# A change to a kernel

A Trainium2 kernel in raw Bass. Each change is traced through the code before it is run; then its result is given, and at the end why.

## The inputs

The reference program's inputs, by name, type and shape:

~~~text
x: float32 [16, 128, 512]
ctx_2048: float32 [16, 128, 512]
L0_xattn_Wq: float32 [512, 128]
L0_xattn_Wkv: float32 [1024, 128]
L0_xattn_Wout: float32 [128, 512]
L0_xattn_bout: float32 [128]
L0_ffn_w_gate: float32 [2048, 512]
L0_ffn_w_up: float32 [2048, 512]
L0_ffn_w_down: float32 [512, 2048]
L1_xattn_Wq: float32 [128, 128]
L1_xattn_bq: float32 [128]
L1_xattn_Wk: float32 [128, 128]
L1_xattn_bk: float32 [128]
L1_xattn_Wv: float32 [128, 128]
L1_xattn_bv: float32 [128]
L1_xattn_Wo: float32 [128, 128]
L1_xattn_bo: float32 [128]
L1_ffn_gate_weight: float32 [32, 512]
L1_ffn_gate_up_proj: float32 [32, 384, 512]
L1_ffn_down_proj: float32 [32, 512, 192]
L1_ffn_similarity: float32 [32, 32]
~~~

## The kernel

This version passes the check below. Parts that the changes do not touch are left out, as marked.

~~~python
import concourse.bass as bass
from concourse import mybir
from contextlib import ExitStack
F32 = mybir.dt.float32
F16 = mybir.dt.float16
BF16 = mybir.dt.bfloat16
U32 = mybir.dt.uint32
I32 = mybir.dt.int32
ACT = mybir.ActivationFunctionType
ALU = mybir.AluOpType
AX = mybir.AxisListType
P = 128
B, S, D = 16, 128, 512
KD = D // P
# ... lines 15 to 17 left out
FF = 2048
NC_ = FF // P
E, TOPK, SEL = 32, 8, 4
SB = 3
CAP = SB * P
# ... lines 23 to 25 left out
Q_EPS = 1e-5
MAGIC = 12582912.0
WS = 64.0
# ... lines 29 to 31 left out
        last = nc.tensor.matmul(out, a, b, start=start and n == 0, stop=stop and n == len(pairs) - 1)
    return last
def layer_norm_scales(nc, tag, stats, mv, rstd):
    with ExitStack() as ctx:
        veps = ctx.enter_context(nc.sbuf_tensor(tag + "veps", [P, B], F32))
        root = ctx.enter_context(nc.sbuf_tensor(tag + "root", [P, B], F32))
        t = ctx.enter_context(nc.sbuf_tensor(tag + "newton", [P, B], F32))
        step = ctx.enter_context(nc.semaphore(tag + "ln_step"))
        rooted = ctx.enter_context(nc.semaphore(tag + "ln_rooted"))
        block = ctx.enter_context(nc.Block())
        @block.vector
        def _(dve):
            for b in range(B):
                dve.bn_aggr(mv[:, b, :], stats[:, b, :]).then_inc(step, 1)
            dve.wait_ge(step, B)
            dve.tensor_scalar(veps[:, :], mv[:, :, 1], LN_EPS, None, ALU.add).then_inc(step, 1)
            dve.wait_ge(rooted, 1)
            dve.reciprocal(rstd[:, :], root[:, :]).then_inc(step, 1)
            dve.wait_ge(step, B + 2)
            dve.tensor_tensor(t[:, :], rstd[:, :], rstd[:, :], ALU.mult).then_inc(step, 1)
            dve.wait_ge(step, B + 3)
            dve.tensor_tensor(t[:, :], t[:, :], veps[:, :], ALU.mult).then_inc(step, 1)
            dve.wait_ge(step, B + 4)
            dve.tensor_scalar(t[:, :], t[:, :], -0.5, 1.5, ALU.mult, ALU.add).then_inc(step, 1)
            dve.wait_ge(step, B + 5)
            dve.tensor_tensor(rstd[:, :], rstd[:, :], t[:, :], ALU.mult).then_inc(step, 1)
        @block.scalar
        def _(act):
            act.wait_ge(step, B + 1)
            act.activation(root[:, :], veps[:, :], ACT.Sqrt).then_inc(rooted, 1)
def split_weights(nc, tag, items):
    with ExitStack() as ctx:
        loaded = ctx.enter_context(nc.semaphore(tag + "w_loaded"))
        scaled = ctx.enter_context(nc.semaphore(tag + "w_scaled"))
        high = ctx.enter_context(nc.semaphore(tag + "w_high"))
        block = ctx.enter_context(nc.Block())
        @block.sync
        def _(sp):
            for src, raw, _, _ in items:
                sp.dma_start(raw, src).then_inc(loaded, 16)
            sp.wait_ge(loaded, 16 * len(items))
        @block.gpsimd
        def _(pool):
            pool.wait_ge(loaded, 16 * len(items))
            for _, raw, _, _ in items:
                pool.tensor_scalar(raw, raw, WS, None, ALU.mult).then_inc(scaled, 1)
        @block.scalar
        def _(act):
            for n, (_, raw, hi, _) in enumerate(items):
                act.wait_ge(scaled, n + 1)
                act.activation(hi, raw, ACT.Copy).then_inc(high, 1)
        @block.vector
        def _(dve):
            for n, (_, raw, hi, lo) in enumerate(items):
                dve.wait_ge(high, n + 1)
                dve.tensor_tensor(lo, raw, hi, ALU.subtract)
def prepare_attention(nc, tag, items, consts, ctx_load, pool_sets, vector_sets, stats, mv, rstd, x_in=None):
    with ExitStack() as ctx:
        sem = lambda n: ctx.enter_context(nc.semaphore(tag + n))
        veps, root, t = (ctx.enter_context(nc.sbuf_tensor(tag + n, [P, B], F32)) for n in ("veps", "root", "newton"))
        loaded, const_in, scaled, high = sem("w_loaded"), sem("consts_in"), sem("w_scaled"), sem("w_high")
        step, rooted, zeroed = sem("ln_step"), sem("ln_rooted"), sem("zeroed")
        x_loaded = [sem(f"x_loaded{q}") for q in range(4)] if x_in else []
        block = ctx.enter_context(nc.Block())
        @block.sync
        def _(sp):
            for src, raw, _, _ in items:
                sp.dma_start(raw, src).then_inc(loaded, 16)
            if x_in:
                x_d, x_all = x_in
                for q in range(4):
                    sp.dma_start(x_all[:, 4 * q:4 * q + 4, :], x_d[4 * q:4 * q + 4, :, :].rearrange("b p n -> p b n")).then_inc(x_loaded[q], 16)
            ctx_load(sp)
            for q in range(len(x_loaded)):
                sp.wait_ge(x_loaded[q], 16)
            sp.wait_ge(loaded, 16 * len(items))
        @block.gpsimd
        def _(pool):
            for place, value, _ in pool_sets[:2]:
                pool.memset(place, value).then_inc(zeroed, 1)
            pool.wait_ge(loaded, 16 * len(items))
            for _, raw, _, _ in items:
                pool.tensor_scalar(raw, raw, WS, None, ALU.mult).then_inc(scaled, 1)
            for place, value, _ in pool_sets[2:]:
                pool.memset(place, value).then_inc(zeroed, 1)
        @block.scalar
        def _(act):
            for place, src in consts:
                act.dma_start(place, src).then_inc(const_in, 16)
            if x_in:
                for n, (_, raw, hi, _) in enumerate(items):
                    act.wait_ge(scaled, n + 1)
                    act.activation(hi, raw, ACT.Copy).then_inc(high, 1)
            act.wait_ge(step, (2 * B if x_in else B) + 1)
            act.activation(root[:, :], veps[:, :], ACT.Sqrt).then_inc(rooted, 1)
            if not x_in:
                for n, (_, raw, hi, _) in enumerate(items):
                    act.wait_ge(scaled, n + 1)
                    act.activation(hi, raw, ACT.Copy).then_inc(high, 1)
            act.wait_ge(const_in, 16 * len(consts))
        @block.vector
        def _(dve):
            def lows():
# ... lines 135 to 149 left out
            dve.tensor_scalar(veps[:, :], mv[:, :, 1], LN_EPS, None, ALU.add).then_inc(step, 1)
# ... lines 151 to 153 left out
            dve.reciprocal(rstd[:, :], root[:, :]).then_inc(step, 1)
            dve.wait_ge(step, first + B + 2)
            dve.tensor_tensor(t[:, :], rstd[:, :], rstd[:, :], ALU.mult).then_inc(step, 1)
# ... lines 157 to 161 left out
            dve.tensor_tensor(rstd[:, :], rstd[:, :], t[:, :], ALU.mult).then_inc(step, 1)
# ... lines 163 to 167 left out
def clear(nc, semaphores):
    with nc.Block() as block:
        @block.gpsimd
        def _(pool):
            nc.clear_and_free_semaphores(semaphores)
# ... lines 173 to 176 left out
def need(eng, sem, count):
    if not isinstance(count, int) or count > 0:
        eng.wait_ge(sem, count)
# ... lines 180 to 185 left out
def over_batches(eng, turn):
    for q in range(2):
        turn((q, q))
    with eng.Fori(1, B // 2 - 1) as it:
        for q in range(2):
# ... lines 191 to 201 stand in the diff
    TILES = 12
    FIRST = 6
# ... lines 204 to 206 left out
    with ExitStack() as ctx:
        sb = lambda n, s, t: ctx.enter_context(nc.sbuf_tensor("a0_" + n, s, t))
        sem = lambda n: semaphores.append(nc.alloc_semaphore(name="a0_" + n)) or semaphores[-1]
        ps = lambda n, s: ctx.enter_context(nc.psum_tensor("a0_" + n, s, F32))
        wq_h, wq_l = sb("wq_h", [P, H * DH0], F16), sb("wq_l", [P, H * DH0], F16)
        wkv_h, wkv_l = sb("wkv_h", [P, 2 * H * DH0], F16), sb("wkv_l", [P, 2 * H * DH0], F16)
        wo = sb("wo", [P, KD, P], F32)
# ... lines 214 to 221 stand in the diff
        ch, cl = sb("ch", [P, D], F16), sb("cl", [P, D], F16)
        negmax = sb("negmax", [P, 2, 2, KD], F32)
# ... lines 224 to 230 stand in the diff
        heads_out = sb("heads_out", [P, 2, KD, D], F32)
        sums_d = nc.dram_tensor("a0_dram_sums", (HG, D), F32, kind="Internal").ap()
        inverse_d = nc.dram_tensor("a0_dram_inverse", (HG, D), F32, kind="Internal").ap()
        ps_max, ps_st, ps_o = ps("ps_max", [P, 2, D]), ps("ps_st", [P, 2, D]), ps("ps_o", [P, 2, D])
        ps_misc, ps_tr = ps("ps_misc", [P, D]), ps("ps_tr", [P, D])
        (ctx_loaded, normed, in_high, inputs_split, projected, evac_high, lows, v_out, max_scores, maxed, tposed, maxrow, rows_in, scores, exped,
         weighted, kept, added, summed, sums_kept, sums_out, compact_in, recip, inverse_out, inverse_in, normalised, out_proj, residual) = (
# ... lines 238 to 243 stand in the diff
        prepare_attention(
# ... lines 245 to 257 stand in the diff
        def _(sp):
            def load_context(n):
                need(sp, inputs_split, n)
                sp.dma_start(ctx_in[:, :], d["ctx"][n, :, :]).then_inc(ctx_loaded, 16)
            def place_maxima(v):
                sp.wait_ge(maxrow, v + 1)
                need(sp, scores, KD * (v - ROWS + 1))
                for i in range(2):
                    at = DH0 * i
                    sp.dma_start(row[at:at + 1, v % ROWS, :], max_rows[KD * i:KD * i + KD, v % 2, :]).then_inc(rows_in, 16)
            def compact_sums(g):
                sp.wait_ge(sums_kept, g + 1)
                need(sp, compact_in, 16 * g)
                for hh in range(HG):
                    at = P // HG * hh
                    sp.dma_start(sums_d[hh:hh + 1, :], sums[at:at + 1, :]).then_inc(sums_out, 16)
# ... lines 274 to 276 left out
            def spread_inverse(g):
                sp.wait_ge(recip, g + 1)
                need(sp, inverse_in, 16 * HG * g)
                sp.dma_start(inverse_d[:, :].rearrange("h (p n) -> (h p) n", n=N16), compact[:, :]).then_inc(inverse_out, 16)
                sp.wait_ge(inverse_out, 16 * (g + 1))
# ... lines 282 to 292 stand in the diff
                    compact_sums(g)
                if s % 8 == 7 and g >= 0:
                    spread_inverse(g)
                if s % STEPS == 15 and s // STEPS + 3 < B:
                    load_context(s // STEPS + 3)
            compact_sums(GROUPS - 1)
# ... lines 299 to 304 stand in the diff
            def split_inputs(n):
                need(pool, in_high, n + 1)
                need(pool, projected, TILES * n)
                pool.tensor_tensor(xl[:, :], xn[:, :], xh[:, :], ALU.subtract)
                pool.tensor_tensor(cl[:, :], ctx_in[:, :], ch[:, :], ALU.subtract).then_inc(inputs_split, 1)
            def add_up(s):
                v, j = s // KD, s % KD
# ... lines 312 to 320 stand in the diff
                    first = total
                pool.tensor_tensor(total, first, probs[:, s % RING, :, :], ALU.add).then_inc(added, 1)
# ... lines 323 to 330 left out
            for s in range(T):
# ... lines 332 to 334 left out
                if s % STEPS == 13 and s // STEPS + 2 < B:
                    split_inputs(s // STEPS + 2)
# ... lines 337 to 339 left out
        def _(pe):
            def project(n, t, bank):
# ... lines 342 to 350 left out
                block_products(nc, bank, pairs, True, True).then_inc(projected, 1)
            def max_products(i):
                n, u, t = i // STEPS, i % STEPS // KD, i % KD
                need(pe, maxed, i)
# ... lines 355 to 361 stand in the diff
                pe.wait_ge(maxed, KD * v + KD)
                need(pe, maxrow, v)
                need(pe, sums_kept, (v - 2) // 2)
                nc.tensor.transpose(ps_tr[0:2 * KD, 0:P], negmax[:, v % 2, :, :].rearrange("p i t -> p (i t)"), ident32[:, :]).then_inc(tposed, 1)
            def score_products(s):
                n, u, j, v = s // STEPS, s % STEPS // KD, s % KD, s // KD
                need(pe, exped, s)
# ... lines 369 to 376 stand in the diff
                last.then_inc(scores, 1)
            def weigh_values(s):
                n, u, j, v = s // STEPS, s % STEPS // KD, s % KD, s // KD
# ... lines 380 to 383 left out
                for half, rows in enumerate(HALVES):
                    h = 2 * u + half
                    last = nc.tensor.matmul(ps_o[rows, v % 2, :], values[:, n % 2, j, DH0 * h:DH0 * h + DH0], probs[:, s % RING, half, :],
                                            start=j == 0, stop=j == KD - 1)
                last.then_inc(weighted, 1)
            def sum_up(g):
                pe.wait_ge(added, 6 * g + 6)
                pe.wait_ge(maxrow, min(2 * g + 4, KD * B))
# ... lines 392 to 404 stand in the diff
                project(0, t, first_bank(t))
            for i in range(KD):
# ... lines 407 to 411 left out
            for s in range(T):
                n, r = s // STEPS, s % STEPS
# ... lines 414 to 426 left out
                if r >= TILES and n > 0:
# ... lines 428 to 430 left out
                        else:
                            pe.wait_ge(residual, n - 1)
# ... lines 433 to 438 stand in the diff
            for k in range(KD):
                project_out(B - 1, k)
        @block.scalar
        def _(act):
# ... lines 443 to 450 stand in the diff
            def input_highs(n):
                need(act, normed, n + 1)
                need(act, ctx_loaded, 16 * n + 16)
                need(act, projected, TILES * n)
                act.activation(xh[:, :], xn[:, :], ACT.Copy)
                act.activation(ch[:, :], ctx_in[:, :], ACT.Copy).then_inc(in_high, 1)
            def exponential(s):
                act.wait_ge(scores, s + 1)
                if s >= RING:
                    act.wait_ge(weighted, s - RING + 1)
                    act.wait_ge(added, added_by(s - RING))
                act.activation(probs[:, s % RING, :, :], ps_st[:, :, :], ACT.Exp).then_inc(exped, 1)
            def take_out(v):
                act.wait_ge(weighted, KD * v + KD)
                need(act, out_proj, v // KD - 1)
                act.activation(heads_out[:, v // KD % 2, v % KD, :], ps_o[:, v % 2, :], ACT.Copy).then_inc(kept, 1)
            def keep_sums(g):
# ... lines 468 to 473 stand in the diff
            input_highs(1)
            for s in range(T):
                n, r = s // STEPS, s % STEPS
# ... lines 477 to 480 left out
                    take_out(s // KD - 1)
                if r < TILES and n + 1 < B:
# ... lines 483 to 488 stand in the diff
        def _(dve):
            def norm(n):
                need(dve, inputs_split, n)
# ... lines 492 to 499 stand in the diff
                if i % KD == 0:
                    need(dve, tposed, v - 1)
                dve.tensor_reduce(negmax[:, v % 2, :, i % KD], ps_max[:, :, :], AX.X, ALU.max, negate=True).then_inc(maxed, 1)
            def keep_rows(v):
                dve.wait_ge(tposed, v + 1)
                need(dve, rows_in, 32 * (v - 1))
                dve.tensor_scalar(max_rows[:, v % 2, :], ps_tr[0:2 * KD, 0:P], 1 / WS, None, ALU.mult).then_inc(maxrow, 1)
            def invert(g):
                dve.wait_ge(compact_in, 16 * (g + 1))
                dve.reciprocal(compact[:, :], compact[:, :]).then_inc(recip, 1)
            def add_residual(n):
                dve.wait_ge(out_proj, n + 1)
                xb = x_all[:, n, :]
# ... lines 513 to 518 stand in the diff
            norm(1)
            for i in range(AHEAD):
# ... lines 521 to 523 left out
            for s in range(T):
                n, r = s // STEPS, s % STEPS
# ... lines 526 to 532 left out
                    maxima(s + AHEAD)
                if s % 8 == 7 and s > 8:
# ... lines 535 to 593 stand in the diff
    AHEAD = 24
    HG = 4
    MR = 96
    M = 2 * DH1
# ... lines 598 to 602 left out
    with ExitStack() as ctx:
        sb = lambda n, s, t: ctx.enter_context(nc.sbuf_tensor("a1_" + n, s, t))
        sem = lambda n: semaphores.append(nc.alloc_semaphore(name="a1_" + n)) or semaphores[-1]
        ps = lambda n, s: ctx.enter_context(nc.psum_tensor("a1_" + n, s, F32))
        w_h, w_l = sb("w_h", [P, 5, P], F16), sb("w_l", [P, 5, P], F16)
        w_raw = sb("w_raw", [P, 5, P], F32)
# ... lines 609 to 614 left out
        qk_h, qk_l = sb("qk_h", [P, 2, D], F16), sb("qk_l", [P, 2, D], F16)
# ... lines 616 to 630 left out
        ps_max, ps_st, ps_o = ps("ps_max", [P, 2, D]), ps("ps_st", [P, 2, D]), ps("ps_o", [P, 2, D])
        ps_misc, ps_tr = ps("ps_misc", [P, D]), ps("ps_tr", [P, D])
        (ctx_loaded, bias_set, normed, in_high, inputs_split, projected, rot_step, rotated, evac_high, lows, ring_set, ones_set,
         max_scores, maxed, tposed, maxrow, rows_in, scores, exped, v_sum, weighted, kept, sums_out, compact_in, recip, inverse_out, inverse_in,
         normalised, out_proj, residual) = (sem(n) for n in (
# ... lines 636 to 650 left out
        block = ctx.enter_context(nc.Block())
# ... lines 652 to 654 left out
        def _(sp):
# ... lines 656 to 672 left out
            def store_sums(g):
                sp.wait_ge(kept, g + 1)
                need(sp, compact_in, 16 * (g - 1))
                for hh in range(HG):
                    at = M * hh + DH1
# ... lines 678 to 767 left out
        def _(pe):
# ... lines 769 to 779 left out
            def max_product(i):
                n, g, t, hh = i // STEPS, i // 16, i % 16 // HG, i % HG
# ... lines 782 to 796 left out
            def score_product(s):
                n, g, j, hh = s // STEPS, s // 16, s % 16 // HG, s % HG
# ... lines 799 to 901 left out
        def _(dve):
# ... lines 903 to 916 left out
            def maxima(i):
# ... lines 918 to 921 left out
                at = KD * (i % HG) + i % 16 // HG
# ... lines 923 to 931 left out
            def invert(g):
                dve.wait_ge(compact_in, 16 * (g + 1))
                dve.reciprocal(compact[:, g % 2, :], compact[:, g % 2, :]).then_inc(recip, 1)
# ... lines 935 to 941 left out
            dve.tensor_scalar(vecs[:, 0:4], vecs[:, 0:4], WS, None, ALU.mult).then_inc(bias_set, 1)
            dve.tensor_scalar(bv[:, :], bv[:, :], WS, None, ALU.mult).then_inc(bias_set, 1)
# ... lines 944 to 954 left out
            for s in range(STEPS * B):
                n, r = s // STEPS, s % STEPS
                if s + AHEAD < STEPS * B:
                    max_step(s + AHEAD)
                elif s + AHEAD == STEPS * B + 2:
# ... lines 960 to 968 left out
                if r == AT_OUT + 1 and n > 0:
                    add_residual(n - 1)
# ... lines 971 to 977 stand in the diff
    LAG = 19
    PREPARED_AT = (2, 6, 10, 14)
    HALF = FF // 2
    VECTOR_BLOCKS = (0, 2, 3)
# ... lines 982 to 990 stand in the diff
        had = sb("had", [P, NA, NA * P], F16)
        ones = sb("ones", [P, P], F32)
# ... lines 993 to 996 left out
        shift = sb("shift", [P, B], F32)
# ... lines 998 to 1002 left out
        hh, hl = sb("hh", [P, 2, NC_, G * P], F16), sb("hl", [P, 2, NC_, G * P], F16)
# ... lines 1004 to 1006 left out
        magic = sb("magic", [P, 2], F32)
        q = sb("q", [P, FF], BF16)
        qT = sb("qT", [P, NC_, P], BF16)
        nothing = sb("nothing", [P, P], F32)
        ps_f = ctx.enter_context(nc.psum_tensor("f_f", [P, NB, NA * P], F32))
        ps_gu = ctx.enter_context(nc.psum_tensor("f_gu", [P, 2, G * P], F32))
        ps_qT = ctx.enter_context(nc.psum_tensor("f_ps_qT", [P, NC_ // 2, P], BF16))
        ps_misc = ctx.enter_context(nc.psum_tensor("f_misc", [P, D], F32))
        (const_in, const_set, had_set, shifted, normed, amax_step, amax_ready, x_rounded, xq_ready, diag_ready, x_tposed, xT_kept, spread, gs_ready,
         g_done, u_done, gate_scaled, silued, h_ready, paired, butterflied, high_done, low_done, f_done, peaked, peak_step, scale_ready, rounded,
         q_ready, q_tposed, qT_kept, y_done, y_added, nothing_set, lower_cleared) = (sem(n) for n in (
# ... lines 1018 to 1020 left out
        block = ctx.enter_context(nc.Block())
# ... lines 1022 to 1030 left out
        def next_tile(n):
            g, at = n // NC_ + 1, n % NC_
# ... lines 1033 to 1043 left out
        SLOTS = range(LAG + 4 * B)
        HIGH_AT = {NB * A + (6 if A in VECTOR_BLOCKS else 7 if A == 1 else 5): A for A in range(CH // NB)}
        @block.sync
        def _(sp):
            sp.dma_start(hb[:, :, :].rearrange("p a n -> p (a n)"), d["had"]).then_inc(const_in, 16)
            sp.dma_start(ident32[:, :], d["ident"]).then_inc(const_in, 16)
            sp.wait_ge(nothing_set, 1)
            for n in range(B):
                lower = y_tok[SEL * P * (B + n):SEL * P * (B + n + 1), :]
                sp.dma_start(lower.rearrange("(p k) (c n) -> p (k c) n", k=SEL, n=P), nothing[:, :].unsqueeze(1).to_broadcast([P, SEL * KD, P])).then_inc(lower_cleared, 16)
            sp.wait_ge(const_in, 32)
            sp.wait_ge(lower_cleared, 16 * B)
# ... lines 1056 to 1071 left out
        def _(pool):
            pool.memset(magic[:, 0:1], MAGIC).then_inc(const_set, 1)
            pool.memset(magic[:, 1:2], -MAGIC).then_inc(const_set, 1)
            pool.memset(ones[:, :], 1.0).then_inc(const_set, 1)
            pool.memset(nothing[:, :], 0.0).then_inc(nothing_set, 1)
            pool.wait_ge(const_in, 32)
            pool.tensor_copy(had[:, :, :].rearrange("p a n -> p (a n)"), hb[:, :, :].rearrange("p a n -> p (a n)")).then_inc(had_set, 1)
            for A in range(CH // NB):
                if A not in VECTOR_BLOCKS:
                    for step in range(4):
                        butterflies(pool, A, step)
                g, blk = A // NA, slice(NB * (A % NA), NB * (A % NA) + NB)
                pool.wait_ge(high_done, A + 1)
                pool.tensor_tensor(hl[:, g % 2, blk, :], hb[:, :, :], hh[:, g % 2, blk, :], ALU.subtract).then_inc(low_done, 1)
        @block.tensor
        def _(pe):
# ... lines 1088 to 1103 left out
            def gate_product(n):
                g, cols = n // NC_, slice(P * (n % NC_), P * (n % NC_) + P)
# ... lines 1106 to 1109 left out
            def up_product(n):
                g, cols = n // NC_, slice(P * (n % NC_), P * (n % NC_) + P)
# ... lines 1112 to 1123 left out
            def transpose_quantised(i, half):
                pe.wait_ge(q_ready, 2 * i + half + 1)
                need(pe, qT_kept, 2 * i + half)
                for c in range(NC_ // 2):
                    at = HALF * half + P * c
# ... lines 1129 to 1335 left out
def mixture_of_experts(nc, x_all, mv, rstd, ident, d, y_tok, out):
    T = B
    with ExitStack() as ctx:
        sb = lambda n, s, t: ctx.enter_context(nc.sbuf_tensor("m_" + n, s, t))
# ... lines 1340 to 1344 left out
        rows = nc.dram_tensor("m_rows", (T * P, 2 * D), F16, kind="Internal").ap()
        table = nc.dram_tensor("m_table", (E * CAP, 2), U32, kind="Internal").ap()
# ... lines 1347 to 1355 left out
    n, q, half = e
# ... lines 1357 to 1366 left out
        n, q, half = tile
        need(pool, scattered[q], 16 * SEL * half)
        pool.sem_inc(held, 1)
        at = TOPK * n + first
        pool.tensor_copy(idx_now[:, q, :], slot[:, at:at + SEL] if isinstance(n, int) else slot[:, bass.ds(at, SEL)]).then_inc(set_, 1)
        at = 2 * TOPK * n + 2 * first
# ... lines 1373 to 1381 left out
def route(nc, xT, comb, w8, slot, flags, rows, table, x_all, mv, rstd, ident, d):
    T, K = B, TOPK
    with ExitStack() as ctx:
        sb = lambda n, s, t: ctx.enter_context(nc.sbuf_tensor("r_" + n, s, t))
        sem = lambda n: ctx.enter_context(nc.semaphore("r_" + n))
# ... lines 1387 to 1392 left out
        before = sb("before", [P, P], F32)
# ... lines 1394 to 1405 left out
        with nc.sbuf_tensor("r_xn", [P, 2, D], F32) as xn, nc.sbuf_tensor("r_xs", [P, 2, 2 * D], F16) as xs, \
                nc.psum_tensor("r_t", [P, 2, 2 * KD, P], F16) as ps_t, nc.psum_tensor("r_l", [P, 2, D], F32) as ps_l, nc.Block() as block:
# ... lines 1408 to 1429 left out
            def _(pool):
                pool.memset(simb[:, :, :], 0.0).then_inc(sim_zero, 1)
                pool.memset(empty[:, :], int(NO_SLOT)).then_inc(pool_set, 1)
                place = places[:, :].rearrange("p (t h k c) -> p t h k c", h=2, k=SEL, c=2)
                for h in range(2):
                    pool.iota(place[:, :, h, :, 0], [[P, T], [0, SEL]], base=0, channel_multiplier=1)
                    pool.iota(place[:, :, h, :, 1], [[SEL * P, T], [1, SEL]], base=SEL * B * P * h, channel_multiplier=SEL)
                def turn(tile):
                    n, q, _ = tile
                    need(pool, high, n + 1)
                    pool.tensor_tensor(xs[:, q, D:2 * D], xn[:, q, :], xs[:, q, 0:D], ALU.subtract).then_inc(split, 1)
                over_tiles(pool, turn)
# ... lines 1442 to 1526 left out
        step, exp_in, exp_done, oh_ready, oht, oht_kept, sim_done, sims_kept = (sem(n) for n in (
            "step", "exp_in", "exp_done", "oh_ready", "oht", "oht_kept", "sim_done", "sims_kept"))
# ... lines 1529 to 1533 left out
            def _(act):
                act.wait_ge(exp_in, 1)
                act.activation(expd[:, :, :], probs[:, :, :], ACT.Exp).then_inc(exp_done, 1)
            @block.gpsimd
            def _(pool):
                pool.wait_ge(slots_made, 1)
                scatter_tokens(pool, slot, places, table, idx_now, tok_now, set_upper, scattered_upper, held, 0)
                pool.wait_ge(slots_made, 2)
                pool.wait_ge(flagged, 1)
                with pool.If(lower_kept(pool, flags) > 0):
                    scatter_tokens(pool, slot, places, table, idx_now, tok_now, set_lower, scattered_lower, held, SEL)
# ... lines 1545 to 1572 left out
                def link(ins):
                    at[0] += 1
                    ins.then_inc(step, 1)
                    dve.wait_ge(step, at[0])
# ... lines 1577 to 1660 left out
def experts_on_slots(nc, flags, rows, table, y_tok, d):
    DB = DFF - P
    LO = slice(P - DB, P)
    GU = KD * 2 * DFF
    WD = 2 * D
    with ExitStack() as ctx:
        sb = lambda n, s, t: ctx.enter_context(nc.sbuf_tensor("s_" + n, s, t))
        sem = lambda n: ctx.enter_context(nc.semaphore("s_" + n))
        raw = sb("raw", [P, 2, GU + WD], F32)
# ... lines 1670 to 1681 left out
        ps_t = ctx.enter_context(nc.psum_tensor("s_t", [P, 2, 2 * KD, P], F16))
# ... lines 1683 to 1689 left out
        idx_in, dest_in, loaded, gathered, y_sent = ([sem(f"{n}{q}") for q in range(2)] for n in ("idx_in", "dest_in", "loaded", "gathered", "y_sent"))
        rows_clear = sem("rows_clear")
        block = ctx.enter_context(nc.Block())
# ... lines 1693 to 1912 left out
def combine_tokens(nc, flags, w8, y_tok, x_all, out):
    BUFS = 4
    with ExitStack() as ctx:
        sb = lambda n, s, t: ctx.enter_context(nc.sbuf_tensor("c_" + n, s, t))
        sem = lambda n: ctx.enter_context(nc.semaphore("c_" + n))
        yg = sb("yg", [P, BUFS, SEL, D], F32)
        loaded_lower, loaded = ([sem(f"{n}{q}") for q in range(BUFS)] for n in ("loaded_lower", "loaded"))
        added_lower, added, partial_lower, partial, stored = (sem(n) for n in ("added_lower", "added", "partial_lower", "partial", "stored"))
        block = ctx.enter_context(nc.Block())
        @block.sync
        def _(sp):
            with sp.If(slots_suffice(sp, flags) > 0):
                def load(n, part, loaded_, added_):
                    need(sp, added_, n - BUFS + 1)
                    at = SEL * P * (B * part + n)
                    sp.dma_start(yg[:, n % BUFS, :, :].rearrange("p k n -> p (k n)"),
                                 y_tok[at:at + SEL * P, :].rearrange("(p k) n -> p (k n)", k=SEL)).then_inc(loaded_[n % BUFS], 16)
                with sp.If(lower_kept(sp, flags) > 0):
                    for n in range(B):
                        load(n, 1, loaded_lower, added_lower)
                    sp.wait_ge(added_lower, B)
                for n in range(B):
                    load(n, 0, loaded, added)
                for q in range(BUFS):
                    sp.wait_ge(loaded[q], 16 * (B // BUFS))
        @block.vector
        def _(dve):
            with dve.If(slots_suffice(dve, flags) > 0):
                def add(n, first, loaded_, partial_, added_):
                    dve.wait_ge(loaded_[n % BUFS], 16 * (n // BUFS) + 16)
                    for k in range(SEL):
                        at = TOPK * n + first + k
                        if k > 0:
                            dve.wait_ge(partial_, (SEL - 1) * n + k)
                        dve.scalar_tensor_tensor(x_all[:, n, :], yg[:, n % BUFS, k, :], w8[:, at:at + 1], x_all[:, n, :], ALU.mult, ALU.add).then_inc(
                            added_ if k == SEL - 1 else partial_, 1)
                with dve.If(lower_kept(dve, flags) > 0):
                    for n in range(B):
                        add(n, SEL, loaded_lower, partial_lower, added_lower)
                    dve.wait_ge(added_lower, B)
                for n in range(B):
                    add(n, 0, loaded, partial, added)
        @block.scalar
        def _(act):
            with act.If(slots_suffice(act, flags) > 0):
                for n in range(B):
                    act.wait_ge(added, n + 1)
                    act.dma_start(out[n, :, :], x_all[:, n, :]).then_inc(stored, 16)
                act.wait_ge(stored, 16 * B)
def experts_on_all(nc, flags, xT, comb, x_all, d, out):
# ... lines 1963 to 1967 left out
    GU = KD * 2 * DFF
    with ExitStack() as ctx:
        sb = lambda n, s, t: ctx.enter_context(nc.sbuf_tensor("e_" + n, s, t))
        sem = lambda n: ctx.enter_context(nc.semaphore("e_" + n))
        waits_held = sem("waits_held")
        raw = sb("raw", [P, GU + 2 * D], F32)
# ... lines 1974 to 1979 left out
        raw_zero, loaded, highed, w_split = sem("raw_zero"), sem("loaded"), sem("highed"), sem("w_split")
# ... lines 1981 to 1983 left out
        block = ctx.enter_context(nc.Block())
# ... lines 1985 to 2004 left out
        def _(pool):
            with pool.If(slots_suffice(pool, flags) < 1):
                pool.memset(h[:, :, 1, :], 0.0).then_inc(raw_zero, 1)
                pool.memset(raw[:, GU + D:GU + 2 * D], 0.0).then_inc(raw_zero, 1)
                pool.sem_inc(h_split, C2)
                with pool.Fori(0, E // U) as it:
                    for s in range(NS):
                        n = NS * it + s
                        pool.wait_ge(h_made, n + 1 + C2)
                        pool.wait_ge(y_done, 4 * n - 4 + C_Y)
                        p = s % 2
                        pool.sem_inc(waits_held, 1)
                        pool.tensor_copy(h_h[:, p, :, :], h[:, p, :, :]).then_inc(h_high, 1)
                        pool.wait_ge(h_high, n + 1)
                        pool.tensor_tensor(h_l[:, p, :, :], h[:, p, :, :], h_h[:, p, :, :], ALU.subtract).then_inc(h_split, 1)
# ... lines 2020 to 2077 left out
        def _(dve):
            with dve.If(slots_suffice(dve, flags) < 1):
                dve.sem_inc(h_made, C2)
                dve.sem_inc(y_added, C2)
                dve.wait_ge(raw_zero, 1)
                def weight_lows(e, u):
                    dve.wait_ge(highed, e + 1)
                    dve.scalar_tensor_tensor(w_l[:, u, :], raw[:, :], WS, w_h[:, u, :], ALU.mult, ALU.subtract).then_inc(w_split, 1)
                def add(n, s):
                    for t in range(4):
# ... lines 2088 to 2091 left out
                        dve.scalar_tensor_tensor(x_all[:, tile, :], ps_y[:, t % 2, :], w, x_all[:, tile, :], ALU.mult, ALU.add).then_inc(y_added, 1)
                expert = [0]
                def turn(it, last):
                    expert[0] = U * it
                    for s in range(NS):
# ... lines 2097 to 2100 left out
                        dve.scalar_tensor_tensor(h[:, p, 0, :], ps_gu[:, 3 * p + 2, :], 1 / WS, sg[:, p, 0, :], ALU.mult, ALU.mult)
                        dve.scalar_tensor_tensor(h[LO, p, 1, :], ps_gu[LO, 3 * p + 1, :], 1 / WS, sg[LO, p, 1, :], ALU.mult, ALU.mult).then_inc(h_made, 1)
# ... lines 2103 to 2112 left out
def build(nc, d, out):
    with ExitStack() as ctx:
        sb = lambda n, s, t: ctx.enter_context(nc.sbuf_tensor(n, s, t))
        x_all = sb("x_all", [P, B, D], F32)
        stats = sb("stats", [P, B, 6], F32)
        mv = sb("mv", [P, B, 2], F32)
        rstd = sb("rstd", [P, B], F32)
# ... lines 2120 to 2128 stand in the diff
def host_layout(np, inp):
    a = {k: np.asarray(v) for k, v in inp.items()}
    col = lambda v: v.reshape(-1, 1)
    half = DH1 // 2
    swap = np.arange(P).reshape(H, 2, half)[:, ::-1, :].reshape(-1)
    arr = {
        "x": a["x"], "ctx": a["ctx_2048"],
        "wq0T": a["L0_xattn_Wq"].T, "wkv0T": a["L0_xattn_Wkv"].T, "wout0T": a["L0_xattn_Wout"].T, "bout0": col(a["L0_xattn_bout"]),
        "wgT": a["L0_ffn_w_gate"].T, "wuT": a["L0_ffn_w_up"].T, "wdT": a["L0_ffn_w_down"].T,
# ... lines 2138 to 2177 left out
~~~

## The check

Each version is built for the chip and then run in the instruction-level simulator with its race detector on. The run must end, and the outputs must be finite and agree with the reference within bounds. A version can fail by a data race, a semaphore race, a deadlock, NaN or inf, wrong values, a read of memory that it has not written, or a refusal by the build. The simulator fills memory that was never written with NaN and refuses most reads of bytes that still belong to an earlier tile.

## Change 1, to the kernel above

~~~diff
--- before.py
+++ after.py
@@ -191,11 +191,18 @@
             turn((2 * it + q, q))
     for q in range(2):
         turn((B - 2 + q, q))
-def first_attention(nc, x_all, stats, mv, rstd, d):
+def first_attention(nc, x_all, stats, mv, rstd, wq, means, d):
     STEPS = 16
     T = STEPS * B
     AHEAD = 8
-    RING = 6
+    RING = 5
+    CHUNKS = 3 * KD * FF // D
+    PER = CHUNKS // 3
+    SLOTS = 3
+    UPS = 3
+    QK = 7
+    SUMMED_FROM, ROUNDED_FROM = STEPS, 8 * STEPS
+    MEANS_AT = 7 * STEPS + 2
     ROWS = 3
     HG = 4
     GROUPS = 2 * B
@@ -214,8 +221,13 @@
         bout = sb("bout", [P, 1], F32)
         ident32 = sb("ident32", [P, P], F32)
         shift = sb("shift", [P, P], F16)
-        ones = sb("ones", [P, P // HG], F32)
-        qk_h, qk_l = sb("qk_h", [P, 2, 2 * KD, D], F16), sb("qk_l", [P, 2, 2 * KD, D], F16)
+        ones = sb("ones", [P, P], F32)
+        magic = sb("magic", [P, 2], F32)
+        w_raw = sb("w_raw", [P, SLOTS, D], F32)
+        w_part = sb("w_part", [P, CHUNKS], F32)
+        w_sums = sb("w_sums", [P, 3], F32)
+        w_inv = sb("w_inv", [P, 3], F32)
+        qk_h, qk_l = sb("qk_h", [P, QK, 2, D], F16), sb("qk_l", [P, QK, 2, D], F16)
         values = sb("values", [P, 2, KD, H * DH0], F32)
         ctx_in, xn = sb("ctx_in", [P, D], F32), sb("xn", [P, D], F32)
         xh, xl = sb("xh", [P, D], F16), sb("xl", [P, D], F16)
@@ -224,7 +236,7 @@
         max_rows = sb("max_rows", [2 * KD, 2, P], F16)
         row = sb("row", [P, ROWS, D], F16)
         probs = sb("probs", [P, RING, 2, D], F32)
-        added_up = sb("added_up", [P, 2, HG, D], F32)
+        added_up = sb("added_up", [P, UPS, 2, D], F32)
         sums = sb("sums", [P, D], F32)
         compact = sb("compact", [P, N16], F32)
         inverse = sb("inverse", [P, 2, D], F32)
@@ -238,6 +250,8 @@
              sem(n) for n in (
                  "ctx_loaded normed in_high inputs_split projected evac_high lows v_out max_scores maxed tposed maxrow rows_in scores exped "
                  "weighted kept added summed sums_kept sums_out compact_in recip inverse_out inverse_in normalised out_proj residual").split())
+        w_in = [sem(f"w_in{q}") for q in range(SLOTS)]
+        w_used, w_rounded, w_step, w_total = (sem(n) for n in ("w_used", "w_rounded", "w_step", "w_total"))
         def first_context(sp):
             sp.dma_start(ctx_in[:, :], d["ctx"][0, :, :]).then_inc(ctx_loaded, 16)
         raw = heads_out[:, 0, :, :].rearrange("p k n -> p (k n)")
@@ -245,13 +259,21 @@
             nc, "a0_", [(d["wq0T"], raw[:, 0:D], wq_h[:, :], wq_l[:, :]), (d["wkv0T"], raw[:, D:3 * D], wkv_h[:, :], wkv_l[:, :])],
             [(ident32[:, :], d["ident"]), (wo[:, :, :], d["wout0T"].rearrange("(k p) n -> p k n", p=P)), (bout[:, :], d["bout0"])],
             first_context,
-            [(row[:, :, :].bitcast(U32), 0, 0), (shift[:, :], WS, 0)], [(ones[:, :], 1.0, 0)], stats, mv, rstd[:, :, 0], (d["x"], x_all))
+            [(row[:, :, :].bitcast(U32), 0, 0), (shift[:, :], WS, 0)], [(ones[:, :], 1.0, 0), (magic[:, 0:1], MAGIC, 0), (magic[:, 1:2], -MAGIC, 0)], stats, mv, rstd[:, :, 0], (d["x"], x_all))
         block = ctx.enter_context(nc.Block())
         def first_bank(t):
             return (ps_misc[:, :], ps_tr[:, :], ps_st[:, 0, :], ps_st[:, 1, :], ps_o[:, 0, :], ps_o[:, 1, :])[t % FIRST]
         def tile_left(eng, n, t):
             need(eng, lows, 8 * n + min(t + 1, 8))
             need(eng, v_out, KD * n + max(t - 7, 0))
+        def chunk_used_at(m):
+            return SUMMED_FROM + 2 * m if m < CHUNKS else ROUNDED_FROM + 2 * (m - CHUNKS)
+        def chunk_at(s):
+            if SUMMED_FROM <= s < SUMMED_FROM + 2 * CHUNKS and s % 2 == 0:
+                return (s - SUMMED_FROM) // 2
+            if ROUNDED_FROM <= s < ROUNDED_FROM + 2 * CHUNKS and s % 2 == 0:
+                return CHUNKS + (s - ROUNDED_FROM) // 2
+            return None
         def added_by(s):
             return 3 * (s // KD) + max(1, s % KD)
         @block.sync
@@ -282,11 +304,19 @@
                 need(sp, normalised, 2 * g)
                 for hh in range(HG):
                     sp.dma_start(inverse[HALVES[hh % 2], hh // 2, :], inverse_d[hh:hh + 1, :].to_broadcast([DH0, D])).then_inc(inverse_in, 16)
+            def load_chunk(m):
+                need(sp, w_used, m - SLOTS + 1)
+                w, c = m % CHUNKS // PER, m % PER
+                src = d[("wgT", "wuT", "wdT")[w]]
+                cols = src.shape[1] // D
+                sp.dma_start(w_raw[:, m % SLOTS, :], src[P * (c // cols):P * (c // cols) + P, D * (c % cols):D * (c % cols) + D]).then_inc(w_in[m % SLOTS], 16)
             load_context(1)
             place_maxima(0)
             load_context(2)
             for s in range(T):
                 g = s // 8 - 1
+                if chunk_at(s + 6) is not None:
+                    load_chunk(chunk_at(s + 6))
                 if s % KD == 2 and s // KD + 1 < KD * B:
                     place_maxima(s // KD + 1)
                 if s % 8 == 4 and g >= 0:
@@ -299,6 +329,8 @@
             spread_inverse(GROUPS - 1)
             sp.wait_ge(ctx_loaded, 16 * B)
             sp.wait_ge(rows_in, 32 * KD * B)
+            for q in range(SLOTS):
+                sp.wait_ge(w_in[q], 16 * 2 * CHUNKS // SLOTS)
             sp.wait_ge(inverse_in, 16 * HG * GROUPS)
         @block.gpsimd
         def _(pool):
@@ -312,9 +344,9 @@
                 if j == 0:
                     return
                 pool.wait_ge(exped, s + 1)
-                total = added_up[:, v // 2 % 2, 2 * (v % 2):2 * (v % 2) + 2, :]
+                total = added_up[:, v % UPS, :, :]
                 if j == 1:
-                    need(pool, summed, v // 2 - 1)
+                    need(pool, summed, (v - UPS) // 2 + 1)
                     first = probs[:, (s - 1) % RING, :, :]
                 else:
                     pool.wait_ge(added, added_by(s - 1))
@@ -355,7 +387,7 @@
                 if t == 0:
                     pe.wait_ge(evac_high, 8 * n + 2 * u + 2)
                 for half, rows in enumerate(HALVES):
-                    last = nc.tensor.matmul(ps_max[:, half, :], qk_h[rows, n % 2, 2 * u, P * t:P * t + P], qk_h[rows, n % 2, 2 * u + 1, :],
+                    last = nc.tensor.matmul(ps_max[:, half, :], qk_h[rows, i // KD % QK, 0, P * t:P * t + P], qk_h[rows, i // KD % QK, 1, :],
                                             start=True, stop=True)
                 last.then_inc(max_scores, 1)
             def transpose_maxima(v):
@@ -369,8 +401,8 @@
                 if j == 0:
                     pe.wait_ge(rows_in, 32 * (v + 1))
                     pe.wait_ge(lows, 8 * n + 2 * u + 2)
-                q_h, q_l = qk_h[:, n % 2, 2 * u, :], qk_l[:, n % 2, 2 * u, :]
-                k_h, k_l = (a[:, n % 2, 2 * u + 1, P * j:P * j + P] for a in (qk_h, qk_l))
+                q_h, q_l = qk_h[:, v % QK, 0, :], qk_l[:, v % QK, 0, :]
+                k_h, k_l = (a[:, v % QK, 1, P * j:P * j + P] for a in (qk_h, qk_l))
                 for m, (a, b) in enumerate(((k_h, q_h), (k_l, q_h), (k_h, q_l), (shift[:, :], row[:, v % ROWS, :]))):
                     for half, rows in enumerate(HALVES):
                         last = nc.tensor.matmul(ps_st[:, half, :], a[rows, :], b[rows, :], start=m == 0, stop=m == 3)
@@ -392,13 +424,18 @@
                 need(pe, sums_kept, g)
                 for hh in range(HG):
                     at = P // HG * hh
-                    last = nc.tensor.matmul(ps_tr[at:at + P // HG, :], ones[:, :], added_up[:, g % 2, hh, :], start=True, stop=True)
+                    last = nc.tensor.matmul(ps_tr[at:at + P // HG, :], ones[:, 0:P // HG], added_up[:, (2 * g + hh // 2) % UPS, hh % 2, :], start=True, stop=True)
                 last.then_inc(summed, 1)
             def project_out(n, k):
                 pe.wait_ge(normalised, KD * n + k + 1)
                 last = nc.tensor.matmul(ps_misc[:, :], wo[:, k, :], heads_out[:, n % 2, k, :], start=k == 0, stop=k == KD - 1)
                 if k == KD - 1:
                     last.then_inc(out_proj, 1)
+            def total_weights():
+                pe.wait_ge(w_step, 1)
+                pe.wait_ge(maxrow, MEANS_AT // KD + 3)
+                need(pe, sums_kept, MEANS_AT // 8)
+                nc.tensor.matmul(ps_tr[:, 0:3], ones[:, :], w_sums[:, :], start=True, stop=True).then_inc(w_total, 1)
             for t in range(TILES):
                 if t >= FIRST:
                     tile_left(pe, 0, t - FIRST)
@@ -433,6 +470,10 @@
                     project_out(n - 1, r - TILES)
                 if s % 8 == 3 and s > 8:
                     sum_up(s // 8 - 1)
+                if s == MEANS_AT + 4:
+                    total_weights()
+                if s == MEANS_AT + 5:
+                    pe.wait_ge(w_step, 3)
             weigh_values(T - 1)
             sum_up(GROUPS - 1)
             pe.wait_ge(residual, B - 1)
@@ -443,8 +484,9 @@
             def evacuate(n, t, bank):
                 act.wait_ge(projected, TILES * n + t + 1)
                 if t < 8:
-                    need(act, scores, STEPS * (n - 1))
-                    act.activation(qk_h[:, n % 2, t, :], bank, ACT.Copy, scale=1 / WS).then_inc(evac_high, 1)
+                    v = KD * n + t // 2
+                    need(act, scores, KD * (v - QK + 1))
+                    act.activation(qk_h[:, v % QK, t % 2, :], bank, ACT.Copy, scale=1 / WS).then_inc(evac_high, 1)
                 else:
                     need(act, weighted, STEPS * (n - 1))
                     act.activation(values[:, n % 2, t - 8, :], bank, ACT.Copy, scale=1 / WS).then_inc(v_out, 1)
@@ -468,6 +510,19 @@
                 act.wait_ge(summed, g + 1)
                 need(act, sums_out, 16 * HG * g)
                 act.activation(sums[:, :], ps_tr[:, :], ACT.Copy).then_inc(sums_kept, 1)
+            def chunk(m):
+                w, c = m % CHUNKS // PER, m % PER
+                raw_w, out_w = w_raw[:, m % SLOTS, :], wq[:, w, D * c:D * c + D]
+                act.wait_ge(w_in[m % SLOTS], 16 * (m // SLOTS + 1))
+                if m < CHUNKS:
+                    act.activation(out_w, raw_w, ACT.Abs, accum_out=w_part[:, m:m + 1]).then_inc(w_used, 1)
+                else:
+                    act.wait_ge(w_step, 3)
+                    act.activation(raw_w, raw_w, ACT.Identity, bias=magic[:, 0:1], scale=w_inv[:, w:w + 1]).then_inc(w_rounded, 1)
+            def chunk_sign(m):
+                w, c = m % CHUNKS // PER, m % PER
+                act.wait_ge(w_rounded, m - CHUNKS + 1)
+                act.activation(wq[:, w, D * c:D * c + D], w_raw[:, m % SLOTS, :], ACT.Sign, bias=magic[:, 1:2], scale=1.0).then_inc(w_used, 1)
             input_highs(0)
             for t in range(TILES):
                 evacuate(0, t, first_bank(t))
@@ -483,6 +538,10 @@
                     evacuate(n + 1, r, ps_misc[:, :])
                 if r == 13 and n + 2 < B:
                     input_highs(n + 2)
+                if chunk_at(s) is not None:
+                    chunk(chunk_at(s))
+                if s > ROUNDED_FROM and chunk_at(s - 1) is not None:
+                    chunk_sign(chunk_at(s - 1))
             take_out(KD * B - 1)
             keep_sums(GROUPS - 1)
         @block.vector
@@ -492,8 +551,9 @@
                 dve.tensor_scalar(xn[:, :], x_all[:, n, :], mv[:, n, 0:1], rstd[:, n, :], ALU.subtract, ALU.mult).then_inc(normed, 1)
             def low(n, t, bank):
                 dve.wait_ge(evac_high, 8 * n + t + 1)
-                need(dve, scores, STEPS * (n - 1))
-                dve.scalar_tensor_tensor(qk_l[:, n % 2, t, :], bank, 1 / WS, qk_h[:, n % 2, t, :], ALU.mult, ALU.subtract).then_inc(lows, 1)
+                v = KD * n + t // 2
+                need(dve, scores, KD * (v - QK + 1))
+                dve.scalar_tensor_tensor(qk_l[:, v % QK, t % 2, :], bank, 1 / WS, qk_h[:, v % QK, t % 2, :], ALU.mult, ALU.subtract).then_inc(lows, 1)
             def maxima(i):
                 v = i // KD
                 dve.wait_ge(max_scores, i + 1)
@@ -513,6 +573,14 @@
                 dve.scalar_tensor_tensor(xb, ps_misc[:, :], bout[:, :], xb, ALU.add, ALU.add).then_inc(residual, 1)
                 dve.wait_ge(residual, n + 1)
                 dve.bn_stats(stats[:, n, :], xb)
+            def weight_sums():
+                dve.wait_ge(w_used, CHUNKS)
+                dve.tensor_reduce(w_sums[:, :], w_part[:, :].rearrange("p (w c) -> p w c", w=3), AX.X, ALU.add).then_inc(w_step, 1)
+            def weight_means():
+                dve.wait_ge(w_total, 1)
+                dve.tensor_scalar(means[:, :], ps_tr[:, 0:3], 1.0 / (D * FF), Q_EPS, ALU.mult, ALU.max).then_inc(w_step, 1)
+                dve.wait_ge(w_step, 2)
+                dve.reciprocal(w_inv[:, :], means[:, :]).then_inc(w_step, 1)
             norm(0)
             for t in range(8):
                 low(0, t, first_bank(t))
@@ -535,59 +603,14 @@
                     invert(s // 8 - 1)
                 if r == 12 and n + 2 < B:
                     norm(n + 2)
+                if s == MEANS_AT:
+                    weight_sums()
+                if s == MEANS_AT + 5:
+                    weight_means()
             add_residual(B - 2)
             invert(GROUPS - 1)
             add_residual(B - 1)
     clear(nc, semaphores)
-def quantise_weights(nc, wq, means, d):
-    N = KD * FF
-    with ExitStack() as ctx:
-        sb = lambda n, s, t: ctx.enter_context(nc.sbuf_tensor("qw_" + n, s, t))
-        sem = lambda n: ctx.enter_context(nc.semaphore("qw_" + n))
-        raw = sb("raw", [P, 3, N], F32)
-        part = sb("part", [P, 3, P], F32)
-        psum_in = sb("psum_in", [P, 3], F32)
-        inv = sb("inv", [P, 3], F32)
-        ones = sb("ones", [P, P], F32)
-        total = ctx.enter_context(nc.psum_tensor("qw_total", [P, 4], F32))
-        loaded, step, one_set, summed = [sem(f"loaded{n}") for n in range(3)], sem("step"), sem("one_set"), sem("summed")
-        block = ctx.enter_context(nc.Block())
-        @block.sync
-        def _(sp):
-            for n, name in enumerate(("wgT", "wuT", "wdT")):
-                sp.dma_start(raw[:, n, :].rearrange("p (k n) -> p k n", k=N // d[name].shape[1]),
-                             d[name].rearrange("(k p) n -> p k n", p=P)).then_inc(loaded[n], 16)
-            for n in range(3):
-                sp.wait_ge(loaded[n], 16)
-        @block.gpsimd
-        def _(pool):
-            pool.memset(ones[:, :], 1.0).then_inc(one_set, 1)
-        @block.tensor
-        def _(pe):
-            pe.wait_ge(one_set, 1)
-            for n in range(3):
-                pe.wait_ge(step, 9 * n + 2)
-                nc.tensor.matmul(total[:, n:n + 1], ones[:, :], psum_in[:, n:n + 1], start=True, stop=True).then_inc(summed, 1)
-        @block.vector
-        def _(dve):
-            for n in range(3):
-                at = [9 * n]
-                def link(ins):
-                    at[0] += 1
-                    ins.then_inc(step, 1)
-                    dve.wait_ge(step, at[0])
-                dve.wait_ge(loaded[n], 16)
-                w = raw[:, n, :]
-                link(dve.tensor_reduce(part[:, n, :], w.rearrange("p (a b) -> p a b", a=P), AX.X, ALU.add, apply_absolute_value=True))
-                link(dve.tensor_reduce(psum_in[:, n:n + 1], part[:, n, :], AX.X, ALU.add))
-                dve.wait_ge(summed, n + 1)
-                link(dve.tensor_scalar(means[:, n:n + 1], total[:, n:n + 1], 1.0 / (D * FF), Q_EPS, ALU.mult, ALU.max))
-                link(dve.reciprocal(inv[:, n:n + 1], means[:, n:n + 1]))
-                link(dve.tensor_scalar(w, w, inv[:, n:n + 1], 1.0, ALU.mult, ALU.min))
-                link(dve.tensor_scalar(w, w, -1.0, MAGIC, ALU.max, ALU.add))
-                link(dve.tensor_scalar(wq[:, n, :], w, -MAGIC, None, ALU.add))
-                at[0] += 2
-                dve.sem_inc(step, 2)
 def rotary_attention(nc, x_all, stats, mv, rstd, d):
     STEPS = 32
     RING = 3
@@ -971,7 +994,7 @@
             invert(GROUPS - 1)
             add_residual(B - 1)
     clear(nc, semaphores)
-def ternary_ffn(nc, x_all, stats, mv, rstd, ident, d, y_tok):
+def ternary_ffn(nc, x_all, stats, mv, rstd, wq, means, ident, d, y_tok):
     G = 4
     NA, NB = 4, 4
     CH = (B // G) * NC_
@@ -982,9 +1005,6 @@
     with ExitStack() as ctx:
         sb = lambda n, s, t: ctx.enter_context(nc.sbuf_tensor("f_" + n, s, t))
         sem = lambda n: ctx.enter_context(nc.semaphore("f_" + n))
-        wq = sb("wq", [P, 3, KD * FF], BF16)
-        means = sb("means", [P, 3], F32)
-        quantise_weights(nc, wq, means, d)
         wg = wq[:, 0, :].rearrange("p (k n) -> p k n", k=KD)
         wu = wq[:, 1, :].rearrange("p (k n) -> p k n", k=KD)
         wd = wq[:, 2, :].rearrange("p (k n) -> p k n", k=NC_)
@@ -2120,9 +2140,10 @@
         ident = sb("ident", [P, P], BF16)
         y_tok = nc.dram_tensor("m_y_tok", (2 * SEL * B * P, D), F32, kind="Internal").ap()
         rstd3 = rstd[:, :].unsqueeze(2)
-        first_attention(nc, x_all, stats, mv, rstd3, d)
-        layer_norm_scales(nc, "ln1_", stats, mv, rstd)
-        ternary_ffn(nc, x_all, stats, mv, rstd3, ident, d, y_tok)
+        with nc.sbuf_tensor("wq", [P, 3, KD * FF], BF16) as wq, nc.sbuf_tensor("means", [P, 3], F32) as means:
+            first_attention(nc, x_all, stats, mv, rstd3, wq, means, d)
+            layer_norm_scales(nc, "ln1_", stats, mv, rstd)
+            ternary_ffn(nc, x_all, stats, mv, rstd3, wq, means, ident, d, y_tok)
         rotary_attention(nc, x_all, stats, mv, rstd3, d)
         layer_norm_scales(nc, "ln3_", stats, mv, rstd)
         mixture_of_experts(nc, x_all, mv, rstd3, ident, d, y_tok, out)
~~~

### Trace

1. Hunks, in order.
- Signature gains `wq, means`. `RING` goes 6 to 5. New constants: CHUNKS = 3*4*2048/512 = 48, PER = 16, SLOTS = 3, UPS = 3, QK = 7, SUMMED_FROM = 16, ROUNDED_FROM = 128, MEANS_AT = 114.
- SBUF: `ones` [P,P], `magic`, `w_raw`, `w_part`, `w_sums`, `w_inv`; `qk_h/qk_l` become [P,7,2,D]; `added_up` becomes [P,3,2,D].
- Semaphores `w_in[3]`, `w_used`, `w_rounded`, `w_step`, `w_total`; two more vector sets.
- SP: `load_chunk` at s when `chunk_at(s+6)` exists, plus final waits.
- Pool: `total` index and `summed` wait.
- PE: qk indices, `sum_up` indices, `total_weights` into `ps_tr`, and a `w_step` wait.
- ACT: `evacuate`, `chunk`, `chunk_sign`. DVE: `low`, `weight_sums`, `weight_means`.
- `quantise_weights` is removed; `wq` and `means` move to `build`.

2. Space, in bytes per partition. Outer: x_all 32768, stats 384, mv 128, rstd 64, ident 256, wq 3*8192*2 = 49152, means 12; sum 82764. Inner, with H*DH0 = 512 as the `raw[:, 0:D]` split shows: wq_h/l 2048, wkv_h/l 4096, wo 2048, bout 4, ident32 512, shift 256, ones 512, magic 8, w_raw 6144, w_part 192, w_sums and w_inv 24, qk 28672, values 16384, ctx_in/xn 4096, xh/xl 2048, ch/cl 2048, negmax 64, max_rows 512, row 3072, probs 20480, added_up 12288, sums 2048, compact 64 (N16 taken as 4*512/128), inverse 4096, heads_out 16384. These sum to 128100. With `prepare_attention`'s 192 the peak in `first_attention` is 211056. The SBUF page of the Trainium skill leaves 224 - 16, about 208 KiB. About 1.9 KB remains, and padding of the tiny tensors costs around 150 bytes. It fits, narrowly.

3. The qk ring. Does `evacuate` overwrite a live slot? v = 4n + t//2 replaces v-7, and it waits scores >= 4*(v-6), which is all four score products of v-7. For v = 7 it waits 4; for v = 63 it waits 228. `max_products` of v-7 precedes those scores on PE, and matmuls complete in order. `low` has the same wait, and the scores of v-7 had waited `lows`, so ACT cannot overtake DVE's read. Stall check: tile r of batch n+1 at s = 16n+r needs 16n + 4*(r//2) - 8; at r = 7 this is 16n+4, already past. Closed in both directions. Readers use `i // KD % QK` and `v % QK`, and those quotients equal 4n+u.

4. `RING` = 5. `exponential(s)` waits weighted s-4 and `added_by(s-5)`. For s = 5, probs slot 0 was read by add_up(1), giving added_by(0) = 1, which is correct. For s = 9, s-5 = 4 needs added 4, the j = 1 addition of v = 1, which itself needs only exped 6. No cycle.

5. `added_up` ring. Pool at j = 1 of v waits summed (v-3)//2+1. v = 2: 0; v = 3: 1; v = 4: 1; v = 5: 2; v = 63: 31. Slot v-3 belongs to group (v-3)//2, so the count is exact. Could this stall? v = 3 starts at s = 13 and sum_up(0) is issued at s = 11, needing added 6, which v = 0 and 1 supply. Generally v = 2g+3 needs sum_up(g), and of the additions sum_up(g) needs only those of v <= 2g+1. PE reads `(2*g + hh//2) % UPS, hh % 2`, the same slots. `ones[:, 0:32]` keeps the old shape.

6. Weight DMAs. Chunk m is loaded at SP s = 10+2m and needs w_used m-2, the use of m-3 at ACT s = 10+2m. In the second pass m = 51 loads at s = 128 and needs 49, the sign of chunk 48 at ACT s = 129. SP therefore trails ACT by up to one iteration. Can ACT s+1 need something SP does later? Rows for v are placed at 4v-2. With s even, (s+1)//4 equals s//4, whose rows went out at an earlier SP iteration. At s = 130 SP waits for ACT 131 (v = 32), then places v = 33 for PE 132. `input_highs(n+2)` at 16n+13 uses a context loaded at 16n-1. project_out at r = 14 needs the inverse spread at 16n+7. The printed parts show no cycle.

7. Semaphore counts: each `w_in[q]` gets 32 loads, 512, and the final wait is 16*2*48//3 = 512. One load per slot is in flight, because reuse waits `w_used`, which follows ACT's wait on `w_in`. That respects the DMA page's warning about shared semaphores. Addresses: wgT has cols = 4, so c = 15 reads rows 384:512 and cols 1536:2048; wdT has cols = 1 and rows up to 2048. Both match the `(k n)` views.

8. ACT work. Abs writes bf16 into `wq` as scrap while `accum_out` goes to fp32 `w_part`; the activation-table page says the accumulator adds fp32 results, so bf16 rounding does not enter. The Trainium skill does not say whether `accum_out` first reads its destination; the operand is an output, each column is written once, and a refusal or NaN here is the residual risk. Phase two rounds in place (inc `w_rounded`), and Sign waits m-47 before reading. Sign overwrites the scrap after w_step 3, which follows w_used 48. The last chunk, 95, is at s = 222 with its sign at 223, inside T = 256. Sign(round(w*inv)) equals the old clipped round: ties at 0.5 go to 0, and larger magnitudes become 1. `magic` bias and `w_inv` scale are [P,1] fp32 SBUF operands, which ACTIVATE takes. `magic` is handed over as a vector set, as `ones` is; the code that sets them is left out.

9. `ps_tr` collision. At PE s = 118 `total_weights` waits w_step 1, maxrow 28+3 = 31 and sums_kept 14. Previous writers are sum_up(13) at s = 115, read by keep_sums(13), count 14; and transposes up to v = 30, read by keep_rows(30), count 31. Is transpose(30) issued by then, and transpose(31) not? Its call line is left out. Bounds: sum_up at s = 115 requires maxrow 30, max products for v = 30 end at i = 123 (s = 115), and SP places v = 30 at s = 118 for PE at 120. v = 31 ends at i = 127, issued at s = 119. So transpose(31) cannot precede without blocking PE on maxima not yet produced, and 31 is the consistent count. PE then holds at s = 119 until w_step 3, so the PSUM read finishes before any later `ps_tr` write.

10. That hold: does DVE reach `weight_means` at s = 119? It needs maxima(127), whose product PE issued at s = 119 before the hold, and invert(13), fed by SP s = 116 from sums_kept 14. SP has no chunk load at s = 106 to 120, since chunk_at(112) to chunk_at(126) are None. `weight_sums` at s = 114 needs chunk 47, used at ACT s = 110. The three w_step increments are linked: reduce, then mean after w_total, then the reciprocal after wait 2. No cycle appears.

11. Removed block: its waits only guarded its own buffers. `wq` and `means` are now written before `first_attention`'s block ends, and the FFN reads them under the same names. The new semaphores enter the `semaphores` list that `clear` receives.

12. Weighing. The riskiest new access is the `ps_tr[:, 0:3]` matmul, closed by `pe.wait_ge(maxrow, MEANS_AT // KD + 3)` before and `pe.wait_ge(w_step, 3)` after. The SBUF margin is slim but positive. No fault is established; the unseen call placement of the transpose and the accumulator output remain as doubt. The forecast is a pass.

Verdict before the run: it passes the check (chance of passing: 82 in 100).

### Result

The version passed the check. It also gave the right result on a Trainium2 chip.

## Why change 1 passed

A near version failed with a data race:

~~~text
PsumBankConflict: PSUM bank conflict (core 0): PE WRITE(a0_ps_tr) and the earlier DVE READ(a0_ps_tr) both use PSUM bank 7, partitions 0-31, and nothing orders them: the earlier instruction is DVE instruction #305 and engine PE is only synchronized with DVE instructions through #304.
Prior Instruction I-10680 : DVE TensorScalarPtr wait:S[a0_rows_in]>=928 out=[dt.float16@a0_max_rows_set:[[256, 8], [1, 128]]] in=[dt.float32@a0_ps_tr_set:[[512, 8], [1, 128]], 0.015625] op0=AluOpType.mult reverse0=False op1=AluOpType.bypass reverse1=False apply_transpose=False is_tensor_scalar_addr=False is_scalar_tensor_tensor=False is_tensor_tensor_scan=False negate_second_output=False  update:S[a0_maxrow]++1
[cut]
~~~

From that version to this one:

~~~diff
--- before.py
+++ after.py
@@ -434,5 +434,5 @@
             def total_weights():
                 pe.wait_ge(w_step, 1)
-                pe.wait_ge(maxrow, MEANS_AT // KD + 2)
+                pe.wait_ge(maxrow, MEANS_AT // KD + 3)
                 need(pe, sums_kept, MEANS_AT // 8)
                 nc.tensor.matmul(ps_tr[:, 0:3], ones[:, :], w_sums[:, :], start=True, stop=True).then_inc(w_total, 1)
~~~

The easiest place to break was the new matmul into `ps_tr[:, 0:3]`, because DVE still reads that bank in `keep_rows`. `MEANS_AT` is 7 * 16 + 2 = 114. `keep_rows(v)` adds one to `maxrow`, so `keep_rows(30)` is finished only at 31. `pe.wait_ge(maxrow, MEANS_AT // KD + 3)` waits for 28 + 3 = 31.

The near version waited for 30, which shows only `keep_rows(29)` done. Its message names the pair. The DVE instruction waits `a0_rows_in` >= 928, and `need(dve, rows_in, 32 * (v - 1))` gives 928 at v = 30. PE was synchronized only through #304, and this read is #305.

The other edges also hold. `need(pe, sums_kept, MEANS_AT // 8)` waits for 14, the copy of group 13. `pe.wait_ge(w_step, 3)` one step later covers the DVE read in `weight_means`.

The deciding rule is the message's own: two engines on one PSUM bank and partitions with nothing ordering them. The PSUM page states the same hazard by bank and quadrant. The full version also gave the right result on the chip; the near version on a chip is not run.

The trace in hindsight. Step 9 decided it: it counted 31 for `keep_rows(30)` and 14 for `keep_sums(13)`, and named the wait that the near version has one too low. Step 9 placed transpose(30) by bounds, since its call line is left out; the near message confirms that its reader, `keep_rows(30)`, comes before the new write. Step 2 rested on a guessed `N16` and padding, and step 8 left the accumulator output open; the pass settles that the space fits and the output is accepted. Step 10 placed the max product before the hold without a printed call; the absence of a hang supports it.

To carry over. When a one-off matmul is put into a PSUM bank that other work shares, count the last access to that bank issued before it on each other engine and check that the wait covers that access, then check that later writers wait for the new reader.
